# A change to a kernel

A Trainium2 kernel in raw Bass. Each change is traced through the code before it is run; then its result is given, and at the end why.

## The inputs

From the reference program:

~~~python
kernel_name = 'mk_adaln_ffn_d2_seqx_r2_8f540e'
~~~

The reference program's inputs, by name, type and shape:

~~~text
x: float32 [4, 1024, 1024]
fside_BxSxS_0: float32 [4, 1024, 1024]
cond_512: float32 [4, 256]
L0_cond_w: float32 [1024]
L0_cond_u: float32 [1024]
L0_ffn_weight: float32 [1024, 1024]
L0_ffn_scale_weight: float32 [1024]
L0_ffn_bias: float32 [1024]
L1_cond_w: float32 [1024]
L1_cond_u: float32 [1024]
L1_ffn_norm_w: float32 [1024]
L1_ffn_router_w: float32 [32, 1024]
L1_ffn_w1: float32 [32, 1024, 1024]
L1_ffn_w2: float32 [32, 512, 1024]
L1_ffn_sg: float32 [1024, 1024]
L1_ffn_su: float32 [1024, 1024]
L1_ffn_sd: float32 [1024, 1024]
~~~

## The kernel

This version passes the check below. Parts that the changes do not touch are left out, as marked.

~~~python
import concourse.bass as bass
from concourse import mybir
from contextlib import ExitStack
import numpy as np
BATCH, SEQ, CH, COND = 4, 1024, 1024, 256
EXPERTS, TOPK, INNER = 32, 4, 512
SHARED = 1024
P = 128
CB = CH // P
TOK = BATCH * SEQ
TT = TOK // P
BLOCKS = BATCH * CB
HALF = SEQ // 2
HT = HALF // P
HALVES = TOK // HALF
PIECE = CB * P
FILLS_PER_UNIT = 8
UNITS_PER_HALF = BLOCKS // HALVES
STEPS = FILLS_PER_UNIT * UNITS_PER_HALF
ROUTED_TILES = TOK * TOPK // P + EXPERTS
SLOT_TILES = ROUTED_TILES + 2
PUT_FILLS = 2
PUTS = 4
GROUPS = 6
GC = CB * 2 * INNER // 4
def step_l(o):
    return 0 if o == 0 else 2 * o - 1
def step_d(o):
    return 2 * o + 2 if o < CB - 1 else 2 * CB - 1
def step_g(j):
    return 2 * CB + 2 * j
L_AT = {step_l(o): o for o in range(CB)}
FIRST_RANK = 2 * CB + 5
D_AT = {step_d(o): o for o in range(CB)}
def adaln_moe(nc, x_t, side_t, cond, w_all, u_all, lin_sb, norm_w, router_t, shared_w, expert_w, out):
    f32, f32r, bf16 = mybir.dt.float32, mybir.dt.float32r, mybir.dt.bfloat16
    i32, u32 = mybir.dt.int32, mybir.dt.uint32
    ALU, ACT, AX = mybir.AluOpType, mybir.ActivationFunctionType, mybir.AxisListType
    ds = bass.ds
    ratio_dram = nc.dram_tensor("ratio_dram", (BLOCKS * P, SEQ), f32).ap()
    gated_dram = nc.dram_tensor("gated_dram", (BLOCKS * P, SEQ), f32).ap()
    rows_dram = nc.dram_tensor("rows_dram", (TOK + P, CH), f32).ap()
    slots_dram = nc.dram_tensor("slots_dram", (SLOT_TILES * P, 4), i32).ap()
    ctx = ExitStack()
    with ctx:
        def sb(name, cols, dt=f32):
            return ctx.enter_context(nc.sbuf_tensor(name, [P, cols], dt))
        def sem(name):
            return ctx.enter_context(nc.semaphore(name))
        OP = CB * HALF
# ... lines 51 to 54 left out
        EW = GROUPS * GC
# ... lines 56 to 58 left out
        SCAN = 9 * SEQ
        work = sb("work", SCAN + 2 * PIECE + OP + 13 * HALF)
        K, X, EK, EKV, W, F, G, H, N = (work[:, i * SEQ:(i + 1) * SEQ] for i in range(9))
        piece_in = [work[:, SCAN + i * PIECE:SCAN + (i + 1) * PIECE] for i in range(2)]
        RES = work[:, SCAN + 2 * PIECE:SCAN + 2 * PIECE + OP]
        part0 = SCAN + 2 * PIECE + OP
        XL0, XL1, C10, C11, RL, Z, SQ, ZS, RS, OV, R, T, SG = (
            work[:, part0 + i * HALF:part0 + (i + 1) * HALF] for i in range(13))
# ... lines 67 to 74 left out
        RESET, LG, CAND, INCL = K, X, EK, H
        HOT = [EKV, W, F, G]
        chosen = N[:, 0:512].bitcast(bf16)
        small, rampf, rev, ramp128, ends = (N[:, 512 + i * 32:512 + (i + 1) * 32] for i in range(5))
        tops = N[:, 768:768 + TOPK * TT]
        EXP30 = float(np.exp(np.float32(30.0)))
        acc = sb("acc", TT * 33)
        rms = sb("rms", TT)
        GT = SLOT_TILES
        gains = acc[:, 0:2 * GT]
        decay = sb("decay", 2 * BLOCKS)
        uu = sb("uu", 2 * BLOCKS)
        ww = sb("ww", 2 * CB)
        lsb = sb("lsb", 2 * CB)
        nrm = sb("nrm", CB)
        rw = sb("rw", CB * EXPERTS)
        ident = sb("ident", P)
        ones = sb("ones", P)
        before = sb("before", P, bf16)
        allb = sb("allb", P, bf16)
        tf = sb("tf", BATCH)
        half_tf = sb("half_tf", BATCH)
        neg_gain = sb("neg_gain", BLOCKS)
        bounds = sb("bounds", EXPERTS + 1, i32)
        finals = sb("finals", EXPERTS, i32)
        row_idx = sb("row_idx", 1, i32)
        add_idx = sb("add_idx", 1, i32)
        ramp = sb("ramp", EXPERTS, i32)
        lsb_neg = sb("lsb_neg", CB)
        put_idx = sb("put_idx", PUTS * TOPK, i32)
        put_val = sb("put_val", PUTS * TOPK * 4, i32)
        ps = [ctx.enter_context(nc.psum_tensor(f"ps{i}", [P, 1024], f32)) for i in range(4)]
        bank = lambda i: ps[i // 2][:, (i % 2) * 512:(i % 2) * 512 + 512]
        Z_BANK, OUT_BANK, SUM_BANK, LOGIT_BANK = (bank(i) for i in range(4, 8))
        ps_cnt = ps[3]
        ps_h, ps_xt, ps_y = ps[0], ps[1], ps[2]
        ps_at = [ps[3][:, 0:256], ps[3][:, 512:768]]
        s = {}
        for name in (
            "k_in x_in ramp consts_in cond_in kc ek ekv euk w_diff h_fwd h_bwd h_sum h_all den g_ln g_inv nf nb "
            "n_sum wv_done num newton1 newton2 sig_steps sig_x gated gated_raw ratio ratio_out gated_out "
            "piece_hi piece_lo product read_out rl_in cl_in c_hi c_lo sig1_steps sig1 c1 z sq z_hi z_lo res "
            "z_tr sums z_copy z_out mean r_ln r_exp newton_r r_set scaled l_tr l_acc silu_steps silu_sig g_r "
            "g_silu a_hi_s a_lo_s o_tr o_copy o_out prep prep_act masks rt rt_act rt_mask rt_pe cnt_copy "
            "fill_set add_idx_set apart entry_ready put_set slots_in gains_set w_hi w_lo w1_read w2_read "
            "rows_in row_idx_set x_tr x_hi x_lo silu_done act_done a_tr a_hi a_lo y_hi y_lo y_out zero_set "
            "zero_out"
        ).split():
            s[name] = sem(name)
        ONE_AHEAD = (
            "o_tr o_copy o_out gated w_lo num ratio_out gated_out a_tr w1_read w2_read act_done x_lo y_lo y_hi"
        ).split()
        piece_sem = [sem(f"piece_in{i}") for i in range(2)]
        put_sem = [sem(f"put_out{i}") for i in range(PUTS)]
        puts_before = lambda q: 16 if q < PUT_FILLS else 0
        xl_sem = [sem(f"xl_in{i}") for i in range(2)]
        w_in = [sem(f"w_in{q}") for q in range(GROUPS)]
        block = ctx.enter_context(nc.Block())
        def apart(eng):
            eng.sem_inc(s["apart"], 1)
        def wait(eng, name, value):
            if not (isinstance(value, int) and value <= 0):
                eng.wait_ge(s[name], value)
        def before_all(h):
            return isinstance(h, int) and h < 0
        def final(h, which=HALVES - 1):
            return isinstance(h, int) and h == which
        def number(step, first):
            return L_AT[step] if first and step < 2 * CB else step - CB
        def products(h, first):
            return [(i, number(i, first)) for i in range(STEPS) if not (first and i in D_AT)]
        def x_added(h, o, first):
            return h * STEPS + (number(step_l(o), first) + 1)
        def summed(h, o):
            return (h + 1) * STEPS + ((o if final(h) else step_d(o)) - CB + 1)
        def scaled_gate(h, j):
            return h * STEPS + (CB + 2 * j + 1)
        def half_rows(h, o):
            return ds((h // 2 * CB + o) * P, P), ds(h % 2 * HALF, HALF)
        def split_piece_lo(eng, h, k):
            eng.wait_ge(s["piece_hi"], h * STEPS + (k + 1))
            eng.tensor_tensor(piece_lo[k % 2], piece_in[k % 2], piece_hi[k % 2].bitcast(f32),
                               ALU.subtract).then_inc(s["piece_lo"], 1)
        def gate_r(eng, h, j):
            eng.wait_ge(s["silu_steps"], (h * CB + j) * 2 + 1)
            eng.tensor_tensor(T, T, R, ALU.mult).then_inc(s["g_r"], 1)
        def gate_silu(eng, h, j):
            eng.wait_ge(s["silu_sig"], h * CB + (j + 1))
            eng.wait_ge(s["g_r"], h * CB + (j + 1))
            eng.tensor_tensor(T, T, SG, ALU.mult).then_inc(s["g_silu"], 1)
        def split_act_lo(eng, h, j):
            eng.wait_ge(s["a_hi_s"], h * CB + (j + 1))
            part = slice(j * HALF, (j + 1) * HALF)
            eng.tensor_tensor(alo_s[:, part], OV, ahi_s[:, part].bitcast(f32), ALU.subtract).then_inc(s["a_lo_s"], 1)
        def low_halves(eng, h, i, first, prev, next_):
            if prev and i == 0:
# ... lines 171 to 174 left out
            if not before_all(h):
                if any(i == a for a, _ in products(h, first)):
                    split_piece_lo(eng, h, number(i, first) + 1)
                for o in range(CB):
                    if i == step_l(o) + 3:
                        eng.wait_ge(s["z_hi"], h * CB + (o + 1))
                        part = slice(o * HALF, (o + 1) * HALF)
                        eng.tensor_tensor(zlo[:, part], Z, zhi[:, part].bitcast(f32), ALU.subtract).then_inc(s["z_lo"], 1)
                for j in range(CB - 1):
                    if i == step_g(j) + 2:
# ... lines 185 to 188 left out
            if next_:
                for c in range(CB):
                    if i == STEPS - CB + c:
                        eng.wait_ge(s["c_hi"], (h + 1) * CB + (c + 1))
                        part = slice(c * HALF, (c + 1) * HALF)
                        eng.tensor_tensor(clo[:, part], RL, chi[:, part].bitcast(f32), ALU.subtract).then_inc(s["c_lo"], 1)
        def expert_loop(eng, tile, last_tile):
            eng.wait_ge(s["gains_set"], 2)
            def group(e, last_tile):
                first = eng.value_load(bounds[0:1, ds(e, 1)], min_val=0, max_val=ROUTED_TILES)
                final = eng.value_load(finals[0:1, ds(e, 1)], min_val=0, max_val=ROUTED_TILES - 1)
                with eng.If(first < final):
                    with eng.Fori(first, final) as g:
                        tile(g, e)
                last_tile(final, e)
            with eng.Fori(0, EXPERTS - 1) as e:
                group(e, last_tile)
            group(EXPERTS - 1, tile)
        def with_halves(eng, unit, fill, tail, loop_q=UNITS_PER_HALF):
            nothing = lambda i: None
            with eng.Fori(0, 2 * UNITS_PER_HALF - 1) as u:
                unit(u, nothing, alone=True)
            unit(2 * UNITS_PER_HALF - 1, lambda i: fill(-1, STEPS - FILLS_PER_UNIT + i, first=False, prev=False, next_=True))
            for q in range(UNITS_PER_HALF):
                unit(2 * UNITS_PER_HALF + q, lambda i: fill(0, q * FILLS_PER_UNIT + i, first=True, prev=False, next_=True))
            with eng.Fori(1, HALVES - 2) as h:
                for q in range(UNITS_PER_HALF):
                    unit(h * UNITS_PER_HALF + (2 * UNITS_PER_HALF + q),
                         lambda i: fill(h, q * FILLS_PER_UNIT + i, first=False, prev=True, next_=True))
            for h in range(HALVES - 2, HALVES):
                for i in range(STEPS):
                    fill(h, i, first=False, prev=True, next_=h < HALVES - 1)
            tail()
        @block.sync
        def _(sp):
# ... lines 224 to 229 left out
            def load_side(u):
                wait(sp, "wv_done", 2 * u)
                sp.dma_start(K, side_t[ds(u % BLOCKS * P, P), :]).then_inc(s["k_in"], 16)
            def load_x(u):
                sp.wait_ge(s["gated"], u + 1)
                sp.dma_start(X, x_t[ds(u % BLOCKS * P, P), :]).then_inc(s["x_in"], 16)
            def load_piece(h, k, src):
                wait(sp, "piece_lo", h * STEPS + (k - 1))
                sp.dma_start(piece_in[k % 2], src).then_inc(piece_sem[k % 2], 16)
# ... lines 239 to 241 left out
            def fill(h, i, first, prev, next_):
                if not before_all(h) and any(i == a for a, _ in products(h, first)):
                    k = number(i, first)
                    ahead = k + 2
                    seq = dict(first_half if first else other)
                    if ahead in seq:
                        load_piece(h, ahead, seq[ahead])
                    elif next_:
                        load_piece(h, ahead, w_of(ahead - (STEPS - CB)))
                    else:
                        load_piece(h, ahead, w_of(step_d(ahead - (STEPS - CB))))
                if not before_all(h):
                    for o in range(CB):
                        rows, cols = half_rows(h, o)
                        if i == step_l(o):
                            wait(sp, "res", h * CB + (o - 1))
                            sp.dma_start(XL[o % 2], x_t[rows, cols]).then_inc(xl_sem[o % 2], 16)
                        if i == (0, 2)[o] if o < 2 else i == step_l(o):
                            wait(sp, "c1", h * CB + o)
                            sp.wait_ge(s["c_lo"], (h + 1) * CB)
                            if o == 0:
                                sp.wait_ge(s["ratio_out"], (h // 2 + 1) * CB * 16 + 1)
                            sp.dma_start(RL, ratio_dram[rows, cols]).then_inc(s["rl_in"], 16)
                        if i == step_l(o) + 4:
                            sp.wait_ge(s["z_copy"], h * CB + (o + 1))
                            to = rows_dram[ds(h * HALF, HALF), o * P:(o + 1) * P].rearrange("(t p) c -> p t c", p=P)
                            sp.dma_start(to, ZS.rearrange("p (t c) -> p t c", c=P)).then_inc(s["z_out"], 16)
                        if prev and i == step_d(o) + 3:
                            store_out(h - 1, o)
                if final(h, HALVES - 2) and i == 2:
                    store_zeros()
                if next_:
                    for c in range(CB):
                        if i == STEPS - CB + c:
                            rows, cols = half_rows(h + 1, c)
                            if c == 0:
                                wait(sp, "c1", h * CB + CB)
                            wait(sp, "c_lo", (h + 1) * CB + c)
                            sp.wait_ge(s["gated_out"], (((h + 1) // 2) * CB + (c + 1)) * 16 + 1)
                            sp.dma_start(RL, gated_dram[rows, cols]).then_inc(s["cl_in"], 16)
            def store_zeros():
                sp.wait_ge(s["zero_set"], 1)
                sp.dma_start(rows_dram[TOK:TOK + P, :], K).then_inc(s["zero_out"], 16)
            def store_out(h, o):
                sp.wait_ge(s["o_copy"], h * CB + (o + 2))
                to = out[ds(h * HALF, HALF), o * P:(o + 1) * P].rearrange("(t p) c -> p t c", p=P)
                sp.dma_start(to, RS.rearrange("p (t c) -> p t c", c=P)).then_inc(s["o_out"], 16)
            def unit(u, fill, alone=False):
                fill(0)
                fill(1)
                fill(2)
                fill(3)
                sp.wait_ge(s["gated"], u + 2)
                sp.dma_start(gated_dram[ds(u * P, P), :], N).then_inc(s["gated_out"], 16)
                load_x(u + 1)
                fill(4)
                fill(5)
                load_side(u + 1)
                fill(6)
                fill(7)
                sp.wait_ge(s["ratio"], u + 1)
                sp.dma_start(ratio_dram[ds(u * P, P), :], N).then_inc(s["ratio_out"], 16)
            def tail():
                for o in range(CB):
                    if o + 2 < CB:
                        load_piece(HALVES, o + 2 - CB, w_of(step_d(o + 2)))
                    if o:
                        store_out(HALVES - 1, o - 1)
                store_out(HALVES - 1, CB - 1)
            sp.wait_ge(s["prep"], 1)
            load_side(0)
            load_x(0)
            for k, src in first_half[:2]:
                load_piece(0, k, src)
            with_halves(sp, unit, fill, tail)
            def load_weights(j):
                for q in range(GROUPS):
                    sp.wait_ge(s["w_lo"], j * GROUPS + q - (GROUPS - 2))
                    sp.dma_start(stage[:, q * GC:(q + 1) * GC],
                                 expert_w[ds((j * GROUPS + q) * P, P), :]).then_inc(w_in[q], 16)
            sp.wait_ge(s["entry_ready"], 1)
            sp.wait_ge(s["read_out"], HALVES * STEPS)
# ... lines 324 to 334 left out
        def _(pool):
# ... lines 336 to 342 left out
            pool.affine_select(out=before[:, :], in_=before[:, :], compare_op=ALU.is_gt, fill=0.0,
                               base=0, pattern=[[1, P]], channel_multiplier=-1).then_inc(s["masks"], 1)
            pool.iota(ramp[:, :], pattern=[[1, EXPERTS]], base=0, channel_multiplier=0).then_inc(s["ramp"], 1)
            def gather_rows(g):
                pool.tensor_copy(row_idx[:, :], slots[:, ds(g * 4, 1)]).then_inc(s["row_idx_set"], 1)
                pool.wait_ge(s["row_idx_set"], g + 1)
                apart(pool)
                pool.indirect_dma_start(hx, None, rows_dram[:, :],
                                        bass.IndirectOffsetOnAxis(row_idx[:, :].bitcast(u32), 0)).then_inc(s["rows_in"], 16)
            def await_y(g):
                pool.wait_ge(s["y_hi"], g + 2)
                pool.wait_ge(s["y_lo"], g + 2)
                pool.wait_ge(s["y_out"], 16 * (g + 1))
            def put_entries(t, par):
# ... lines 357 to 360 left out
                t = t * PUTS + par
                pool.tensor_copy(idx, where[:, ds(t * TOPK, TOPK)]).then_inc(s["put_set"], 1)
                pool.tensor_copy(val, entry[:, ds(t * TOPK * 4, TOPK * 4)]).then_inc(s["put_set"], 1)
                pool.wait_ge(s["put_set"], 2 * t + 2)
                for k in range(TOPK):
                    apart(pool)
                    pool.indirect_dma_start(slots_dram[:, :], bass.IndirectOffsetOnAxis(idx[:, k:k + 1].bitcast(u32), 0),
                                            val[:, 4 * k:4 * k + 4], None).then_inc(put_sem[par], 16)
            def empty_slots():
                pool.wait_ge(s["res"], HALVES * CB)
                pool.iota(entry.rearrange("p (t k w) -> p t k w", k=TOPK, w=4)[:, :, :, 0],
                          pattern=[[P, TT], [0, TOPK]], base=0, channel_multiplier=1).then_inc(s["ramp"], 1)
                pool.memset(slots, 0).then_inc(s["fill_set"], 1)
                pool.wait_ge(s["fill_set"], 1)
# ... lines 375 to 381 left out
                        .then_inc(put_sem[q], 16)
            def fill(h, i, first, prev, next_):
                if final(h) and i == FIRST_RANK + 1:
                    empty_slots()
                if final(h, HALVES - 2) and i == 2:
                    pool.wait_ge(s["zero_set"], 1)
                    pool.dma_start(out[TOK:TOK + P, :], K).then_inc(s["y_out"], 16)
                if not final(h) or i <= FIRST_RANK:
                    low_halves(pool, h, i, first, prev, next_)
            def unit(u, fill, alone=False):
                for i in range(FILLS_PER_UNIT):
                    fill(i)
                if alone:
                    pool.wait_ge(s["ek"], u + 1)
                    pool.tensor_tensor(EKV, EK, K, ALU.mult).then_inc(s["ekv"], 1)
                    for l in range(2):
                        pool.wait_ge(s["h_all"], u * 2 + l + 1)
                        pool.tensor_tensor(W, W, K, ALU.mult).then_inc(s["wv_done"], 1)
            split_piece_lo(pool, 0, 0)
            with_halves(pool, unit, fill, lambda: None)
            pool.wait_ge(s["entry_ready"], 1)
            for q in range(PUT_FILLS):
                pool.wait_ge(put_sem[q], 16)
            for par in range(PUTS):
                put_entries(0, par)
            with pool.Fori(1, TT // PUTS) as t:
                for par in range(PUTS):
                    put_entries(t, par)
            pool.wait_ge(s["zero_out"], 16)
            pool.wait_ge(s["z_out"], 16 * HALVES * CB)
            pool.wait_ge(s["o_out"], 16 * HALVES * CB + 1)
            pool.wait_ge(s["slots_in"], 16)
            gather_rows(0)
# ... lines 415 to 417 left out
            with pool.Fori(0, tiles) as g:
                pool.wait_ge(s["x_tr"], g + 2)
                gather_rows(g + 2)
                await_y(g)
                pool.tensor_copy(add_idx[:, :], slots[:, ds(g * 4, 1)]).then_inc(s["add_idx_set"], 1)
                pool.wait_ge(s["add_idx_set"], g + 1)
                apart(pool)
                pool.indirect_dma_start(out[:, :], bass.IndirectOffsetOnAxis(add_idx[:, :].bitcast(u32), 0),
                                        y, None, compute_op=ALU.add).then_inc(s["y_out"], 16)
            pool.wait_ge(s["rows_in"], (tiles + 2) * 16)
            pool.wait_ge(s["y_out"], (tiles + 1) * 16)
        @block.scalar
        def _(sc):
            sc.wait_ge(s["prep"], 1)
            sc.activation(tf[:, :], tf[:, :], ACT.Sigmoid).then_inc(s["prep_act"], 1)
            sc.wait_ge(s["cond_in"], 32)
            sc.activation(ww[:, :], ww[:, :], ACT.Exp).then_inc(s["prep_act"], 1)
            sc.wait_ge(s["prep_act"], 2)
            sc.activation(ww[:, :], ww[:, :], ACT.Exp, scale=-1.0).then_inc(s["prep_act"], 1)
            def sigmoid(place, src, steps, n, out_sem, bias=0.0):
                sc.activation(place, src, ACT.Exp, scale=-1.0, bias=bias).then_inc(s[steps], 1)
                sc.wait_ge(s[steps], n * 2 + 1)
                sc.activation(place, place, ACT.Ln, bias=ones[:, 0:1]).then_inc(s[steps], 1)
                sc.wait_ge(s[steps], n * 2 + 2)
                sc.activation(place, place, ACT.Exp, scale=-1.0).then_inc(s[out_sem], 1)
            def side_exp(u):
                sc.wait_ge(s["kc"], u + 1)
                sc.activation(EK, EK, ACT.Exp).then_inc(s["ek"], 1)
            def unit(u, fill, alone=False):
                fill(0)
                def euk(l):
                    sc.wait_ge(s["num"], u * 2 + l + 1)
                    apart(sc)
                    sc.activation(W, K, ACT.Exp, bias=uu[:, ds(u + l * BLOCKS, 1)]).then_inc(s["euk"], 1)
                def inverse(l):
                    sc.wait_ge(s["den"], u * 2 + l + 1)
                    sc.activation(G, H, ACT.Ln).then_inc(s["g_ln"], 1)
                    sc.wait_ge(s["g_ln"], u * 2 + l + 1)
                    sc.activation(G, G, ACT.Exp, scale=-1.0).then_inc(s["g_inv"], 1)
                euk(0)
                sc.wait_ge(s["x_in"], (u + 1) * 16)
                sigmoid(X, X, "sig_steps", u, "sig_x")
                fill(1)
                fill(2)
                inverse(0)
                fill(3)
                euk(1)
                fill(4)
                fill(5)
                fill(6)
                inverse(1)
                fill(7)
                side_exp(u + 1)
            def split_piece(h, k):
                wait(sc, "product", h * STEPS + (k - 1))
                n = (h * (STEPS // 2) + (k // 2 + 1)) * 16
                sc.wait_ge(piece_sem[k % 2], n)
                sc.activation(piece_hi[k % 2], piece_in[k % 2], ACT.Copy).then_inc(s["piece_hi"], 1)
            def silu(h, j):
                sc.wait_ge(s["read_out"], scaled_gate(h, j))
                wait(sc, "g_silu", h * CB + j)
                sigmoid(SG, T, "silu_steps", h * CB + j, "silu_sig")
            def act_hi(h, j):
                sc.wait_ge(s["read_out"], scaled_gate(h, j) + 1)
                if j == 0:
                    wait(sc, "product", h * STEPS + CB)
                sc.activation(ahi_s[:, j * HALF:(j + 1) * HALF], OV, ACT.Copy).then_inc(s["a_hi_s"], 1)
            def out_copy(h, o):
                sc.wait_ge(s["o_tr"], h * CB + (o + 2))
                sc.wait_ge(s["o_out"], (h * CB + o) * 16 + 1)
                sc.activation(RS, OUT_BANK, ACT.Copy).then_inc(s["o_copy"], 1)
            def fill(h, i, first, prev, next_):
                if not before_all(h):
                    if any(i == a for a, _ in products(h, first)):
                        split_piece(h, number(i, first) + 1)
                    for o in range(CB):
                        if prev and i == step_d(o) + 2:
                            out_copy(h - 1, o)
                        if i == step_l(o) + 3:
                            sc.wait_ge(s["z_tr"], h * CB + (o + 1))
                            wait(sc, "z_out", (h * CB + o) * 16)
                            sc.activation(ZS, Z_BANK, ACT.Copy).then_inc(s["z_copy"], 1)
                        if i == step_l(o) + 2:
                            sc.wait_ge(s["z"], h * CB + (o + 1))
                            part = slice(o * HALF, (o + 1) * HALF)
                            if o == 0:
                                wait(sc, "product", h * STEPS - CB)
                            sc.activation(zhi[:, part], Z, ACT.Copy).then_inc(s["z_hi"], 1)
                            wait(sc, "sums", h * CB + o)
                            sc.activation(SQ, C1[o % 2], ACT.Square).then_inc(s["sq"], 1)
                    for o in range(CB):
                        if i == step_l(o) + 1:
                            sc.wait_ge(s["read_out"], x_added(h, o, first))
                            wait(sc, "res", h * CB + (o - 1))
                            sigmoid(C1[o % 2], XL[o % 2], "sig1_steps", h * CB + o, "sig1", bias=lsb_neg[:, o:o + 1])
                    if i == 2 * CB:
                        sc.wait_ge(s["mean"], h + 1)
                        sc.activation(R, SQ, ACT.Ln).then_inc(s["r_ln"], 1)
                        sc.wait_ge(s["r_ln"], h + 1)
                        sc.activation(R, R, ACT.Exp, scale=-0.5).then_inc(s["r_exp"], 1)
                if prev and i == 0:
                    silu(h - 1, CB - 1)
                if prev and i == 1:
                    act_hi(h - 1, CB - 1)
                if not before_all(h):
                    for j in range(CB - 1):
                        if i == step_g(j) + 2:
                            silu(h, j)
                        if i == step_g(j) + 3:
                            act_hi(h, j)
                if next_:
                    for c in range(CB):
                        if i == STEPS - CB + c:
                            sc.wait_ge(s["cl_in"], ((h + 1) * CB + (c + 1)) * 16)
                            if c == 0 and not before_all(h):
                                sc.wait_ge(s["product"], h * STEPS + CB)
                            sc.activation(chi[:, c * HALF:(c + 1) * HALF], RL, ACT.Copy).then_inc(s["c_hi"], 1)
                if final(h) and i == FIRST_RANK:
                    sc.wait_ge(s["rt_mask"], 1)
                    sc.activation(tops, tops, ACT.Exp).then_inc(s["rt_act"], 1)
            def tail():
                silu(HALVES - 1, CB - 1)
                act_hi(HALVES - 1, CB - 1)
                for o in range(CB):
                    if o + 1 < CB:
                        split_piece(HALVES, o + 1 - CB)
                    if o:
                        out_copy(HALVES - 1, o - 1)
                out_copy(HALVES - 1, CB - 1)
            sc.wait_ge(s["consts_in"], 64)
            sc.wait_ge(s["masks"], 4)
            sc.activation(lsb_neg[:, :], lsb[:, CB:2 * CB], ACT.Copy, scale=-1.0).then_inc(s["prep_act"], 1)
            sc.wait_ge(s["prep_act"], 4)
            sc.preload_act_table_set("natural_log_exp_and_others")
            split_piece(0, 0)
            side_exp(0)
            with_halves(sc, unit, fill, tail)
            sc.wait_ge(s["entry_ready"], 1)
            sc.wait_ge(s["product"], HALVES * STEPS)
            sc.wait_ge(s["a_lo_s"], HALVES * CB)
            def split_x(g):
                sc.wait_ge(s["x_tr"], g + 1)
                sc.activation(xhi, ps_xt[:, :], ACT.Copy).then_inc(s["x_hi"], 1)
            def split_weights(j, q, g):
                sc.wait_ge(w_in[q], (j + 1) * 16)
                if g is not None:
                    sc.wait_ge(s["w1_read"] if q < 4 else s["w2_read"], g * 4 + (q - 2) if q < 4 else g * 2 + (q - 4))
                sc.activation(whi[:, q * GC:(q + 1) * GC], stage[:, q * GC:(q + 1) * GC],
                              ACT.Copy).then_inc(s["w_hi"], 1)
            def silu(g, a):
                sc.wait_ge(s["w1_read"], g * 4 + 2 * a + 3)
                sc.wait_ge(s["a_tr"], g * 2 + 1)
                apart(sc)
                sc.activation(act[:, a * 256:a * 256 + 256], ps_h[:, a * 512:a * 512 + 256], ACT.Silu,
                              scale=gains[:, ds(g + GT, 1)]).then_inc(s["silu_done"], 1)
            def split_act(g, a):
                sc.wait_ge(s["a_tr"], g * 2 + a + 2)
                sc.wait_ge(s["w2_read"], g * 2 + 1)
                sc.activation(ahi[:, a * 256:a * 256 + 256], ps_at[a], ACT.Copy).then_inc(s["a_hi"], 1)
            def weigh(g):
                sc.wait_ge(s["w2_read"], g * 2 + 3)
                sc.wait_ge(s["y_out"], (g + 1) * 16)
                apart(sc)
                sc.activation(y[:, 0:512], ps_y[:, 0:512], ACT.Copy, scale=gains[:, ds(g, 1)]).then_inc(s["y_hi"], 1)
            def tile(g, j):
                silu(g, 0)
                silu(g, 1)
                split_act(g, 0)
                split_act(g, 1)
                split_x(g + 1)
                weigh(g)
# ... lines 589 to 606 left out
        def _(ve):
            ve.wait_ge(s["cond_in"], 32)
            ve.reduce_sum(tf[:, :], work[:, 0:BATCH * COND].rearrange("p (b d) -> p b d", b=BATCH),
                          axis=AX.X).then_inc(s["prep"], 1)
            ve.wait_ge(s["prep_act"], 3)
            ve.tensor_scalar(half_tf[:, :], tf[:, :], 0.5, 0.5, ALU.mult, ALU.add).then_inc(s["prep"], 1)
            for b in range(BATCH):
                ve.tensor_scalar(neg_gain[:, b * CB:(b + 1) * CB], tf[:, b:b + 1].to_broadcast([P, CB]), -0.2, -0.8,
                                 ALU.mult, ALU.add).then_inc(s["prep"], 1)
            ve.wait_ge(s["prep"], 2 + BATCH)
            for l in range(2):
                for b in range(BATCH):
                    ve.tensor_scalar(decay[:, l * BLOCKS + b * CB:l * BLOCKS + (b + 1) * CB], ww[:, l * CB:(l + 1) * CB],
                                     half_tf[:, b:b + 1], None, ALU.mult).then_inc(s["prep"], 1)
            ve.wait_ge(s["prep"], 2 + 3 * BATCH)
            ve.wait_ge(s["consts_in"], 64)
            def clip(u):
                ve.wait_ge(s["k_in"], (u + 1) * 16)
                ve.tensor_scalar(EK, K, 30.0, None, ALU.min).then_inc(s["kc"], 1)
            def unit(u, fill, alone=False):
                fill(0)
                ve.wait_ge(s["ek"], u + 1)
                if not alone:
                    ve.tensor_tensor(EKV, EK, K, ALU.mult).then_inc(s["ekv"], 1)
                for l in range(2):
                    n = u * 2 + l
                    d = decay[:, ds(u + l * BLOCKS, 1)].to_broadcast([P, SEQ])
                    ve.tensor_tensor_scan(H, d, EK, 0.0, ALU.mult, ALU.add).then_inc(s["h_fwd"], 1)
                    ve.tensor_tensor_scan(G[:, ::-1], d, EK[:, ::-1], 0.0, ALU.mult, ALU.add).then_inc(s["h_bwd"], 1)
                    fill(4 * l + 1)
                    ve.wait_ge(s["euk"], n + 1)
                    ve.scalar_tensor_tensor(W, W, EXP30, EK, ALU.min, ALU.subtract).then_inc(s["w_diff"], 1)
                    ve.wait_ge(s["h_bwd"], n + 1)
                    ve.wait_ge(s["h_fwd"], n + 1)
                    ve.tensor_tensor(H, H, G, ALU.add).then_inc(s["h_sum"], 1)
                    ve.wait_ge(s["h_sum"], n + 1)
                    ve.wait_ge(s["w_diff"], n + 1)
                    ve.tensor_tensor(H, H, W, ALU.add).then_inc(s["h_all"], 1)
                    ve.wait_ge(s["h_all"], n + 1)
                    ve.tensor_scalar(H, H, 1e-8, None, ALU.max).then_inc(s["den"], 1)
                    if l == 0:
                        ve.wait_ge(s["ekv"], u + 1)
                    ve.tensor_tensor_scan(F, d, EKV, 0.0, ALU.mult, ALU.add).then_inc(s["nf"], 1)
                    if l == 0:
                        ve.wait_ge(s["ratio_out"], u * 16 + 1)
                    else:
                        ve.wait_ge(s["gated_out"], (u + 1) * 16 + 1)
                    ve.tensor_tensor_scan(N[:, ::-1], d, EKV[:, ::-1], 0.0, ALU.mult, ALU.add).then_inc(s["nb"], 1)
                    fill(4 * l + 2)
                    if not alone:
                        ve.tensor_tensor(W, W, K, ALU.mult).then_inc(s["wv_done"], 1)
                    ve.wait_ge(s["nf"], n + 1)
                    ve.wait_ge(s["nb"], n + 1)
                    ve.tensor_tensor(F, F, N, ALU.add).then_inc(s["n_sum"], 1)
                    ve.wait_ge(s["n_sum"], n + 1)
                    ve.wait_ge(s["wv_done"], n + 1)
                    ve.tensor_tensor(F, F, W, ALU.add).then_inc(s["num"], 1)
                    fill(4 * l + 3)
                    if l == 1:
                        clip(u + 1)
                    ve.wait_ge(s["g_inv"], n + 1)
                    ve.wait_ge(s["den"], n + 1)
                    ve.tensor_tensor(N, H, G, ALU.mult).then_inc(s["newton1"], 1)
                    ve.wait_ge(s["newton1"], n + 1)
                    ve.scalar_tensor_tensor(N, N, 2.0, G, ALU.subtract, ALU.mult).then_inc(s["newton2"], 1)
                    ve.wait_ge(s["newton2"], n + 1)
                    ve.wait_ge(s["num"], n + 2)
                    ve.scalar_tensor_tensor(N, F, neg_gain[:, ds(u, 1)], N, ALU.mult, ALU.mult)\
                        .then_inc(s["gated_raw"] if l == 0 else s["ratio"], 1)
                    if l == 0:
                        ve.wait_ge(s["gated_raw"], u + 1)
                        ve.wait_ge(s["sig_x"], u + 1)
                        ve.tensor_tensor(N, N, X, ALU.mult).then_inc(s["gated"], 1)
                        fill(4)
            steps = [0]
            def done(instruction):
                steps[0] += 1
                instruction.then_inc(s["rt"], 1)
                ve.wait_ge(s["rt"], steps[0])
# ... lines 686 to 710 left out
            def rank_early(portion):
                if portion == 0:
                    ve.wait_ge(s["ratio_out"], 16 * BLOCKS + 1)
                    ve.wait_ge(s["l_acc"], HALVES - 1)
                    done(ve.tensor_copy(rampf, ramp[:, :]))
# ... lines 716 to 723 left out
            def rank_end():
                done(ve.tensor_copy(small, tops[:, 0:TT]))
                ve.tensor_tensor(tops3, tops3, small.rearrange("p (o t) -> p o t", o=1).to_broadcast([P, TOPK, TT]),
                                 ALU.subtract).then_inc(s["rt_mask"], 1)
                done(ve.tensor_tensor(CAND, HOT[0], HOT[1], ALU.add))
                done(ve.tensor_tensor(CAND, CAND, HOT[2], ALU.add))
                ve.tensor_tensor(chosen, CAND, HOT[3], ALU.add).then_inc(s["rt_mask"], 1)
            def write_entries():
                ve.wait_ge(s["ramp"], 2)
                ve.wait_ge(s["rt_act"], 1)
                done(ve.reduce_sum(small, tops.rearrange("p (k t) -> p t k", k=TOPK), axis=AX.X))
                done(ve.reciprocal(small, small))
                done(ve.tensor_tensor(entry4[:, :, :, 1], tops.rearrange("p (k t) -> p t k", k=TOPK),
                                      small.rearrange("p (t o) -> p t o", o=1).to_broadcast([P, TT, TOPK]), ALU.mult))
                done(ve.tensor_copy(entry4[:, :, :, 2], rms[:, :].rearrange("p (t o) -> p t o", o=1).to_broadcast([P, TT, TOPK])))
                done(ve.memset(entry4[:, :, :, 3], 0.0))
            def count_before():
                ve.wait_ge(s["rt_pe"], 1)
                ve.tensor_copy(et(LG), ps_cnt[:, :].rearrange("p (t e) -> p e t", e=EXPERTS)).then_inc(s["cnt_copy"], 1)
                ve.wait_ge(s["cnt_copy"], 1)
                done(ve.tensor_tensor_scan(INCL, RESET, LG, 0.0, ALU.mult, ALU.add))
                done(ve.tensor_tensor(LG, INCL, LG, ALU.subtract))
# ... lines 746 to 759 left out
            def place_start():
                ve.wait_ge(s["rt_pe"], 2)
                done(ve.tensor_tensor(te(CAND), te(ps_cnt[:, :]), by_te(LG), ALU.add))
                done(ve.tensor_tensor(te(CAND), te(CAND), per_e(small), ALU.add))
            def place_choice(k):
                done(ve.tensor_tensor(INCL, HOT[k], CAND, ALU.mult))
                done(ve.reduce_sum(small, te(INCL), axis=AX.X))
                done(ve.tensor_copy(where.rearrange("p (t k) -> p t k", k=TOPK)[:, :, k], small))
                if k == TOPK - 1:
                    ve.memset(small, 0.0).then_inc(s["entry_ready"], 1)
            def route():
                ve.wait_ge(s["l_acc"], HALVES)
                rank(TT - HT, TT, list(range(TOPK)))
                rank_end()
                write_entries()
                count_before()
                set_bounds()
                place_start()
                for k in range(TOPK):
                    place_choice(k)
            def await_product(h, k):
                ve.wait_ge(s["product"], h * STEPS + (k + 1))
            def gate_scaled(h, j):
                k = CB + 2 * j
                await_product(h, k)
                wait(ve, "read_out", h * STEPS + (CB + 2 * j))
                ve.tensor_tensor(T, bank(k % 4), R, ALU.mult).then_inc(s["read_out"], 1)
            def gated_up(h, j):
                k = CB + 2 * j + 1
                await_product(h, k)
                ve.wait_ge(s["g_silu"], h * CB + (j + 1))
                wait(ve, "a_lo_s", h * CB + j)
                if j == 0:
                    ve.wait_ge(s["o_tr"], h * CB + 1)
                ve.tensor_tensor(OV, bank(k % 4), T, ALU.mult).then_inc(s["read_out"], 1)
            def down(h, o, k, hk):
                await_product(hk, k)
                if o == 0:
                    ve.wait_ge(s["a_lo_s"], (h + 1) * CB)
                ve.wait_ge(s["o_tr"], h * CB + (o + 1))
                ve.wait_ge(s["res"], h * CB + (o + 1))
                ve.tensor_tensor(OV, bank(k % 4), RES[:, o * HALF:(o + 1) * HALF], ALU.add).then_inc(s["read_out"], 1)
# ... lines 802 to 875 left out
            def tail():
                gate_scaled(HALVES - 1, CB - 1)
                gate_r(ve, HALVES - 1, CB - 1)
                gate_silu(ve, HALVES - 1, CB - 1)
                gated_up(HALVES - 1, CB - 1)
                split_act_lo(ve, HALVES - 1, CB - 1)
                for o in range(CB):
                    if o + 1 < CB:
                        split_piece_lo(ve, HALVES, o + 1 - CB)
                    down(HALVES - 1, o, o - CB, HALVES)
# ... lines 886 to 888 left out
            def split_x(g):
                ve.wait_ge(s["x_hi"], g + 1)
                ve.tensor_tensor(xlo, ps_xt[:, :], xhi.bitcast(f32), ALU.subtract).then_inc(s["x_lo"], 1)
            def split_weights(j, q):
                ve.wait_ge(s["w_hi"], j * GROUPS + q + 1)
                ve.tensor_tensor(wlo[:, q * GC:(q + 1) * GC], stage[:, q * GC:(q + 1) * GC],
                                 whi[:, q * GC:(q + 1) * GC].bitcast(f32), ALU.subtract).then_inc(s["w_lo"], 1)
            def gate_up(g, a):
                ve.wait_ge(s["silu_done"], g * 2 + a + 1)
                part = act[:, a * 256:a * 256 + 256]
                ve.scalar_tensor_tensor(part, ps_h[:, a * 512 + 256:a * 512 + 512], gains[:, ds(g + GT, 1)], part,
                                        ALU.mult, ALU.mult).then_inc(s["act_done"], 1)
            def split_act(g, a):
                ve.wait_ge(s["a_hi"], g * 2 + a + 1)
                ve.tensor_tensor(alo[:, a * 256:a * 256 + 256], ps_at[a], ahi[:, a * 256:a * 256 + 256].bitcast(f32),
                                 ALU.subtract).then_inc(s["a_lo"], 1)
            def weigh(g):
                ve.wait_ge(s["w2_read"], g * 2 + 3)
                ve.wait_ge(s["y_out"], (g + 1) * 16)
                ve.tensor_scalar(y[:, 512:1024], ps_y[:, 512:1024], gains[:, ds(g, 1)], None, ALU.mult).then_inc(s["y_lo"], 1)
            def tile(g, j):
                gate_up(g, 0)
                gate_up(g, 1)
                split_act(g, 0)
                split_act(g, 1)
                split_x(g + 1)
                weigh(g)
# ... lines 916 to 940 left out
            def product(h, k, hi, lo, ready, at):
                pe.wait_ge(s["piece_lo"], h * STEPS + (k + 1))
                wait(pe, "read_out", h * STEPS + (k - 3))
                for c in range(CB):
                    if ready:
                        pe.wait_ge(s[ready], at + (c + 1))
                    part = slice(c * HALF, (c + 1) * HALF)
                    for w, op in ((piece_hi, hi), (piece_hi, lo), (piece_lo, hi)):
                        last = pe.matmul(bank(k % 4), w[k % 2][:, c * P:(c + 1) * P], op[:, part],
                                         start=(c == 0 and w is piece_hi and op is hi), stop=(c == CB - 1 and w is piece_lo))
                last.then_inc(s["product"], 1)
# ... lines 952 to 965 left out
            def logits_by_token(h):
                pe.wait_ge(s["scaled"], h * 2 + 2)
                pe.wait_ge(s["z_copy"], h * CB + CB)
                for t in range(HT):
                    last = pe.transpose(Z_BANK[:, t * P:(t + 1) * P], Z[:, t * P:(t + 1) * P], ident[:, :])
                last.then_inc(s["l_tr"], 1)
            def out_by_token(h, o):
                pe.wait_ge(s["read_out"], summed(h, o))
                pe.wait_ge(s["o_copy"], h * CB + (o + 1))
                for t in range(HT):
                    last = pe.transpose(OUT_BANK[:, t * P:(t + 1) * P], OV[:, t * P:(t + 1) * P], ident[:, :])
                last.then_inc(s["o_tr"], 1)
            def count_chosen(before_each):
                if before_each:
                    pe.wait_ge(s["cnt_copy"], 1)
                else:
                    pe.wait_ge(s["rt_mask"], 2)
                for h in range(2):
                    last = pe.matmul(ps_cnt[:, h * 512:h * 512 + 512], (before if before_each else allb)[:, :],
                                     chosen[:, h * 512:h * 512 + 512], start=True, stop=True)
                last.then_inc(s["rt_pe"], 1)
# ... lines 987 to 1015 left out
            def transpose_x(g):
                pe.wait_ge(s["rows_in"], (g + 1) * 16)
                pe.wait_ge(s["x_lo"], g + 1)
                for c in range(CB):
                    last = pe.transpose(ps_xt[:, c * P:(c + 1) * P], hx[:, c * P:(c + 1) * P], ident[:, :])
                last.then_inc(s["x_tr"], 1)
            def transpose_act(g, a):
                pe.wait_ge(s["act_done"], g * 2 + a + 2)
                for i in range(2):
                    at = a * 256 + i * P
                    last = pe.transpose(ps_at[a][:, i * P:(i + 1) * P], act[:, at:at + P], ident[:, :])
                last.then_inc(s["a_tr"], 1)
# ... lines 1028 to 1058 left out
def kernel(x, fside_BxSxS_0, cond_512, L0_cond_w, L0_cond_u, L0_ffn_weight, L0_ffn_scale_weight, L0_ffn_bias,
# ... lines 1060 to 1075 left out
    arrays = {
# ... lines 1077 to 1080 left out
        "u_all": np.concatenate([np.tile(by_partition(u), (1, BATCH)) for u in (L0_cond_u, L1_cond_u)], 1),
# ... lines 1082 to 1089 left out
    ins = [nc.dram_tensor(k, v.shape, mybir.dt.from_np(v.dtype), kind="ExternalInput").ap() for k, v in arrays.items()]
    out = nc.dram_tensor("out", (TOK + P, CH), mybir.dt.float32, kind="ExternalOutput").ap()
# ... lines 1092 to 1095 left out
~~~

## The check

Each version is built for the chip and then run in the instruction-level simulator with its race detector on. The run must end, and the outputs must be finite and agree with the reference within bounds. A version can fail by a data race, a semaphore race, a deadlock, NaN or inf, wrong values, a read of memory that it has not written, or a refusal by the build. The simulator fills memory that was never written with NaN and refuses most reads of bytes that still belong to an earlier tile.

## Change 1, to the kernel above

~~~diff
--- before.py
+++ after.py
@@ -84,6 +84,8 @@
         gains = acc[:, 0:2 * GT]
         decay = sb("decay", 2 * BLOCKS)
         uu = sb("uu", 2 * BLOCKS)
+        open_part, past, edge, cap, low = (sb(name, 2 * BLOCKS) for name in ("open_part", "past", "edge", "cap", "low"))
+        edge_in = sb("edge_in", 2)
         ww = sb("ww", 2 * CB)
         lsb = sb("lsb", 2 * CB)
         nrm = sb("nrm", CB)
@@ -111,8 +113,8 @@
         ps_at = [ps[3][:, 0:256], ps[3][:, 512:768]]
         s = {}
         for name in (
-            "k_in x_in ramp consts_in cond_in kc ek ekv euk w_diff h_fwd h_bwd h_sum h_all den g_ln g_inv nf nb "
-            "n_sum wv_done num newton1 newton2 sig_steps sig_x gated gated_raw ratio ratio_out gated_out "
+            "k_in x_in ramp consts_in cond_in kc ek ekv euk h_fwd h_edge h_bwd h_all den g_ln g_inv nf n_edge nb "
+            "wv_done num newton1 newton2 sig_steps sig_x gated gated_raw ratio ratio_out gated_out "
             "piece_hi piece_lo product read_out rl_in cl_in c_hi c_lo sig1_steps sig1 c1 z sq z_hi z_lo res "
             "z_tr sums z_copy z_out mean r_ln r_exp newton_r r_set scaled l_tr l_acc silu_steps silu_sig g_r "
             "g_silu a_hi_s a_lo_s o_tr o_copy o_out prep prep_act masks rt rt_act rt_mask rt_pe cnt_copy "
@@ -122,7 +124,7 @@
         ).split():
             s[name] = sem(name)
         ONE_AHEAD = (
-            "o_tr o_copy o_out gated w_lo num ratio_out gated_out a_tr w1_read w2_read act_done x_lo y_lo y_hi"
+            "o_tr o_copy o_out gated w_lo num ratio ratio_out gated_out a_tr w1_read w2_read act_done x_lo y_lo y_hi"
         ).split()
         piece_sem = [sem(f"piece_in{i}") for i in range(2)]
         put_sem = [sem(f"put_out{i}") for i in range(PUTS)]
@@ -149,6 +151,7 @@
             return (h + 1) * STEPS + ((o if final(h) else step_d(o)) - CB + 1)
         def scaled_gate(h, j):
             return h * STEPS + (CB + 2 * j + 1)
+        PREP = 2 + 3 * BATCH
         def half_rows(h, o):
             return ds((h // 2 * CB + o) * P, P), ds(h % 2 * HALF, HALF)
         def split_piece_lo(eng, h, k):
@@ -299,7 +302,7 @@
                 load_side(u + 1)
                 fill(6)
                 fill(7)
-                sp.wait_ge(s["ratio"], u + 1)
+                sp.wait_ge(s["ratio"], u + 2)
                 sp.dma_start(ratio_dram[ds(u * P, P), :], N).then_inc(s["ratio_out"], 16)
             def tail():
                 for o in range(CB):
@@ -391,12 +394,6 @@
             def unit(u, fill, alone=False):
                 for i in range(FILLS_PER_UNIT):
                     fill(i)
-                if alone:
-                    pool.wait_ge(s["ek"], u + 1)
-                    pool.tensor_tensor(EKV, EK, K, ALU.mult).then_inc(s["ekv"], 1)
-                    for l in range(2):
-                        pool.wait_ge(s["h_all"], u * 2 + l + 1)
-                        pool.tensor_tensor(W, W, K, ALU.mult).then_inc(s["wv_done"], 1)
             split_piece_lo(pool, 0, 0)
             with_halves(pool, unit, fill, lambda: None)
             pool.wait_ge(s["entry_ready"], 1)
@@ -549,6 +546,9 @@
             sc.activation(lsb_neg[:, :], lsb[:, CB:2 * CB], ACT.Copy, scale=-1.0).then_inc(s["prep_act"], 1)
             sc.wait_ge(s["prep_act"], 4)
             sc.preload_act_table_set("natural_log_exp_and_others")
+            sc.wait_ge(s["prep"], PREP + 3)
+            sc.activation(past[:, :], open_part[:, :], ACT.Ln).then_inc(s["prep_act"], 1)
+            sc.wait_ge(s["prep"], PREP + 8)
             split_piece(0, 0)
             side_exp(0)
             with_halves(sc, unit, fill, tail)
@@ -618,52 +618,66 @@
                 for b in range(BATCH):
                     ve.tensor_scalar(decay[:, l * BLOCKS + b * CB:l * BLOCKS + (b + 1) * CB], ww[:, l * CB:(l + 1) * CB],
                                      half_tf[:, b:b + 1], None, ALU.mult).then_inc(s["prep"], 1)
-            ve.wait_ge(s["prep"], 2 + 3 * BATCH)
+            ve.wait_ge(s["prep"], PREP)
             ve.wait_ge(s["consts_in"], 64)
+            ve.tensor_scalar(open_part[:, :], decay[:, :], -1.0, 1.0, ALU.mult, ALU.add).then_inc(s["prep"], 1)
+            ve.wait_ge(s["prep"], PREP + 1)
+            ve.scalar_tensor_tensor(open_part[:, :], decay[:, :], 1.0, open_part[:, :], ALU.add, ALU.mult).then_inc(s["prep"], 1)
+            ve.wait_ge(s["prep"], PREP + 2)
+            ve.tensor_scalar(open_part[:, :], open_part[:, :], 1e-12, None, ALU.max).then_inc(s["prep"], 1)
+            ve.wait_ge(s["prep"], PREP + 3)
+            ve.reciprocal(low[:, :], open_part[:, :]).then_inc(s["prep"], 1)
+            ve.wait_ge(s["prep"], PREP + 4)
+            ve.tensor_tensor(edge[:, :], low[:, :], decay[:, :], ALU.mult).then_inc(s["prep"], 1)
+            ve.tensor_scalar(cap[:, :], low[:, :], EXP30, None, ALU.mult).then_inc(s["prep"], 1)
+            ve.wait_ge(s["prep"], PREP + 6)
+            ve.tensor_scalar(low[:, :], low[:, :], 1e-8, None, ALU.mult).then_inc(s["prep"], 1)
+            ve.wait_ge(s["prep_act"], 5)
+            ve.tensor_tensor(uu[:, :], uu[:, :], past[:, :], ALU.subtract).then_inc(s["prep"], 1)
+            ve.wait_ge(s["prep"], PREP + 8)
             def clip(u):
                 ve.wait_ge(s["k_in"], (u + 1) * 16)
                 ve.tensor_scalar(EK, K, 30.0, None, ALU.min).then_inc(s["kc"], 1)
             def unit(u, fill, alone=False):
                 fill(0)
                 ve.wait_ge(s["ek"], u + 1)
-                if not alone:
-                    ve.tensor_tensor(EKV, EK, K, ALU.mult).then_inc(s["ekv"], 1)
+                ve.tensor_tensor(EKV, EK, K, ALU.mult).then_inc(s["ekv"], 1)
+                ve.wait_ge(s["ratio"], u + 1)
                 for l in range(2):
                     n = u * 2 + l
-                    d = decay[:, ds(u + l * BLOCKS, 1)].to_broadcast([P, SEQ])
-                    ve.tensor_tensor_scan(H, d, EK, 0.0, ALU.mult, ALU.add).then_inc(s["h_fwd"], 1)
-                    ve.tensor_tensor_scan(G[:, ::-1], d, EK[:, ::-1], 0.0, ALU.mult, ALU.add).then_inc(s["h_bwd"], 1)
+                    at = ds(u + l * BLOCKS, 1)
+                    d = decay[:, at].to_broadcast([P, SEQ])
+                    ve.tensor_tensor_scan(F, d, EK, 0.0, ALU.mult, ALU.add).then_inc(s["h_fwd"], 1)
+                    ve.wait_ge(s["h_fwd"], n + 1)
+                    ve.tensor_scalar(edge_in[:, 0:1], F[:, SEQ - 1:SEQ], edge[:, at], None, ALU.mult).then_inc(s["h_edge"], 1)
+                    ve.wait_ge(s["h_edge"], n + 1)
+                    ve.tensor_tensor_scan(H[:, ::-1], d, F[:, ::-1], edge_in[:, 0:1], ALU.mult, ALU.add).then_inc(s["h_bwd"], 1)
                     fill(4 * l + 1)
                     ve.wait_ge(s["euk"], n + 1)
-                    ve.scalar_tensor_tensor(W, W, EXP30, EK, ALU.min, ALU.subtract).then_inc(s["w_diff"], 1)
                     ve.wait_ge(s["h_bwd"], n + 1)
-                    ve.wait_ge(s["h_fwd"], n + 1)
-                    ve.tensor_tensor(H, H, G, ALU.add).then_inc(s["h_sum"], 1)
-                    ve.wait_ge(s["h_sum"], n + 1)
-                    ve.wait_ge(s["w_diff"], n + 1)
-                    ve.tensor_tensor(H, H, W, ALU.add).then_inc(s["h_all"], 1)
+                    ve.scalar_tensor_tensor(H, W, cap[:, at], H, ALU.min, ALU.add).then_inc(s["h_all"], 1)
                     ve.wait_ge(s["h_all"], n + 1)
-                    ve.tensor_scalar(H, H, 1e-8, None, ALU.max).then_inc(s["den"], 1)
+                    ve.tensor_scalar(H, H, low[:, at], None, ALU.max).then_inc(s["den"], 1)
                     if l == 0:
                         ve.wait_ge(s["ekv"], u + 1)
                     ve.tensor_tensor_scan(F, d, EKV, 0.0, ALU.mult, ALU.add).then_inc(s["nf"], 1)
+                    ve.wait_ge(s["nf"], n + 1)
+                    ve.tensor_scalar(edge_in[:, 1:2], F[:, SEQ - 1:SEQ], edge[:, at], None, ALU.mult).then_inc(s["n_edge"], 1)
                     if l == 0:
                         ve.wait_ge(s["ratio_out"], u * 16 + 1)
                     else:
                         ve.wait_ge(s["gated_out"], (u + 1) * 16 + 1)
-                    ve.tensor_tensor_scan(N[:, ::-1], d, EKV[:, ::-1], 0.0, ALU.mult, ALU.add).then_inc(s["nb"], 1)
+                    ve.wait_ge(s["n_edge"], n + 1)
+                    ve.tensor_tensor_scan(N[:, ::-1], d, F[:, ::-1], edge_in[:, 1:2], ALU.mult, ALU.add).then_inc(s["nb"], 1)
                     fill(4 * l + 2)
-                    if not alone:
-                        ve.tensor_tensor(W, W, K, ALU.mult).then_inc(s["wv_done"], 1)
-                    ve.wait_ge(s["nf"], n + 1)
+                    ve.scalar_tensor_tensor(W, W, cap[:, at], K, ALU.min, ALU.mult).then_inc(s["wv_done"], 1)
                     ve.wait_ge(s["nb"], n + 1)
-                    ve.tensor_tensor(F, F, N, ALU.add).then_inc(s["n_sum"], 1)
-                    ve.wait_ge(s["n_sum"], n + 1)
                     ve.wait_ge(s["wv_done"], n + 1)
-                    ve.tensor_tensor(F, F, W, ALU.add).then_inc(s["num"], 1)
+                    ve.tensor_tensor(F, N, W, ALU.add).then_inc(s["num"], 1)
                     fill(4 * l + 3)
                     if l == 1:
                         clip(u + 1)
+                    ve.wait_ge(s["num"], n + 2)
                     ve.wait_ge(s["g_inv"], n + 1)
                     ve.wait_ge(s["den"], n + 1)
                     ve.tensor_tensor(N, H, G, ALU.mult).then_inc(s["newton1"], 1)
~~~

### Trace

1. The diff, in order.
 - New SBUF: `open_part`, `past`, `edge`, `cap`, `low` (`2 * BLOCKS` = 64 columns each) and `edge_in` (2 columns).
 - Semaphores `w_diff`, `h_sum`, `n_sum` go; `h_edge`, `n_edge` come. `ratio` joins `ONE_AHEAD`. `PREP = 2 + 3 * BATCH` = 14.
 - SP waits `ratio` at `u + 2`.
 - Pool's `alone` block (`ekv`, `wv_done`) goes.
 - ScalarE gains an `ACT.Ln` into `past` and two waits on `prep`.
 - VectorE gains eight setup instructions and now rewrites `uu`.
 - The unit body: F takes the forward scan, H the backward scan over F seeded from `edge_in`; `cap` and `low` replace constants; Pool's work moves to VectorE; a wait on `num` moves ahead of newton1.

2. Is the algebra the same? The old denominator is fwd + bwd − EK + min(W, e^30), that is the sum of d^|i−j|·EK_j plus the capped W. A backward scan over the forward scan F gives that two-sided sum divided by (1 − d²), provided the state entering at index SEQ is the continued tail: d·F_last·(1 + d² + …) = F_last·d/(1 − d²). `edge` is `low * decay` with `low` = 1/open_part and open_part = (1 − d)(1 + d). The match is exact. W becomes exp(K + uu − ln open), that is W/open; `cap` is e^30/open and the floor 1e-8/open. The old numerator F + N + (W − EK)·K equals the two-sided EKV sum plus W·K, and the new `F = N + W` is that over open. Both sides carry 1/open, so the ratio is unchanged.

3. Range: open_part is clamped to 1e-12, so `cap` stays near 1e25 and sums near 1e28, within fp32. Sums of positive terms lose no relative accuracy. For d near 1, 1 − d is taken before the product, so cancellation does not enter.

4. Setup counts. `prep` reaches 1 + 1 + 4 + 8 = 14 = PREP. Then open_part gives 15, 16, 17, reciprocal 18, `edge` and `cap` 19 and 20, `low` 21, `uu` 22 = PREP + 8. Each dependent read has its wait: reciprocal after PREP + 3, `edge` and `cap` after PREP + 4, in-place `low` after PREP + 6, so both readers of the old `low` are done. `prep_act`: sigmoid, two exps, `lsb_neg` make 4, the Ln makes 5, and VectorE waits for 5 before reading `past`.

5. Can the two engines block each other here? ScalarE needs PREP + 3, which VectorE reaches with `prep_act` 3 and `consts_in` 64; VectorE needs 5, which ScalarE reaches after PREP + 3. No cycle. The Ln comes after `preload_act_table_set("natural_log_exp_and_others")`, and the Trainium skill's page on activation LUTs says that set has both exp and ln. `uu` is read by euk only after ScalarE's PREP + 8. The load of `uu` is among left-out lines; the old ScalarE code read it behind `consts_in` 64, and VectorE waits for that too.

6. `ratio` with one ahead. VectorE at u = 0 waits for 1, met by the initial increment; at u = 1 for 2, met by unit 0's final instruction; at u = 31 for 32. SP waits u + 2, that is unit u's own increment. The lines that raise the `ONE_AHEAD` names are left out, but the list is the mechanism and `gated` uses it identically. No other printed line waits on `ratio`.

7. F now is written early: does anything still read it? At l = 0 the last reader is the previous unit's `ratio` instruction, closed by `ve.wait_ge(s["ratio"], u + 1)`. At l = 1 it is l = 0's final product, closed by the wait on `gated_raw`. The nf scan overwrites F after `h_bwd` and `h_edge` were waited for. The num write of F comes after `nb`, and `n_edge` was waited for before nb. These waits matter, since each puts a write of F after an earlier read of it.

8. H: the backward scan overwrites it. VectorE's newton1 read is closed by `newton1`; ScalarE's Ln read by `g_inv`. In the unit body G is no longer written by VectorE; ScalarE writes it after `den` of this n, which VectorE issues after waiting for the earlier `newton2`. Ordered.

9. N: newton1 writes N while num may still read it. The old `n_sum` wait covered that kind of read; the new `ve.wait_ge(s["num"], n + 2)` ahead of newton1 covers this one (num has one ahead, so n + 2 is this n). The nb write still waits for `ratio_out` or `gated_out`.

10. W and K. h_all reads W, waited for through `h_all`; wv_done rewrites it in place and is waited for before num; euk for the next n waits on num. load_side(u + 1) waits for `wv_done` 2u + 2, the second l, by which time EKV (ekv waited at l = 0) and both euk reads of K are over.

11. clip(u + 1) overwrites EK: its readers on VectorE are the forward scans (each waited by `h_fwd`) and the EKV product (`ekv`). EKV is rewritten after nf was waited for through `wait_ge(s["nf"], n + 1)`. With Pool's block gone, no other engine writes EKV or W here except euk.

12. `edge_in`: column 0 is written, `h_edge` waited, then read by the scan, whose `h_bwd` is waited before the next write. Column 1 likewise through `n_edge` and `nb`. Every byte is written before its read.

13. Operands. The scan seed is a `[P, 1]` pointer; the skill's VectorE page names a `tensor_tensor_scan` with a pointer scalar. `cap[:, at]`, `low[:, at]`, `edge[:, at]` are fp32 `[P, 1]` with a register offset, as `neg_gain[:, ds(u, 1)]` is. All start at partition 0.

14. Pool's loop over the first 15 units now has an empty body. Nothing printed shows that the builder refuses one. Pool then reaches its fills earlier, and those wait on their own semaphores (`low_halves` is partly left out).

15. Growth is 1288 bytes per partition; the full total cannot be formed, as several buffers are on left-out lines. One semaphore fewer is used.

16. No step produced a fault. The riskiest new access is the forward scan into F at a unit's start, closed by `ve.wait_ge(s["ratio"], u + 1)`; next is newton1 over N, closed by the moved wait on `num`. What remains open is space and the empty Pool loop. The forecast is a pass.

Verdict before the run: it passes the check (chance of passing: 84 in 100).

### Result

The version passed the check. It also gave the right result on a Trainium2 chip.

## Why change 1 passed

A near version failed with a data race:

~~~text
RaceCondition: Single-core race (core 0)
WRITE(work) without proper synchronization with prior op READ(work) which is DVE instruction #52, but this WRITE is only synchronized with DVE instructions through #51.
[cut]
~~~

From that version to this one:

~~~diff
--- before.py
+++ after.py
@@ -125,5 +125,5 @@
             s[name] = sem(name)
         ONE_AHEAD = (
-            "o_tr o_copy o_out gated w_lo num ratio_out gated_out a_tr w1_read w2_read act_done x_lo y_lo y_hi"
+            "o_tr o_copy o_out gated w_lo num ratio ratio_out gated_out a_tr w1_read w2_read act_done x_lo y_lo y_hi"
         ).split()
         piece_sem = [sem(f"piece_in{i}") for i in range(2)]
@@ -303,5 +303,5 @@
                 fill(6)
                 fill(7)
-                sp.wait_ge(s["ratio"], u + 1)
+                sp.wait_ge(s["ratio"], u + 2)
                 sp.dma_start(ratio_dram[ds(u * P, P), :], N).then_inc(s["ratio_out"], 16)
             def tail():
@@ -643,4 +643,5 @@
                 ve.wait_ge(s["ek"], u + 1)
                 ve.tensor_tensor(EKV, EK, K, ALU.mult).then_inc(s["ekv"], 1)
+                ve.wait_ge(s["ratio"], u + 1)
                 for l in range(2):
                     n = u * 2 + l
~~~

The easiest place to break is the new forward scan into F, `ve.tensor_tensor_scan(F, d, EK, 0.0, ALU.mult, ALU.add)`, at the start of each unit. Before the change that scan wrote H, and F was first written by the EKV scan, later in the unit. Now F is overwritten while the previous unit's last instruction, the one that increments `ratio` and reads F, may still be running. Issue order on VectorE does not settle this: the Trainium skill's VectorE page says the drain does not make a same-engine read-after-write safe, and the near version's message shows that the checker wants a semaphore for this write after a read as well.

`ve.wait_ge(s["ratio"], u + 1)` ahead of the `l` loop closes it. `ratio` joins `ONE_AHEAD`, so unit 0 passes and unit u waits for unit u − 1; SP's wait becomes `u + 2` to match.

The near version lacks exactly these lines. Its message names a WRITE of `work` against a READ by DVE #52, synchronised only through #51. Counting printed VectorE instructions from 1, with 22 of setup and one for `clip(0)`, #51 is unit 0's second newton2 and #52 its `ratio` instruction. The write is then likely unit 1's scan into F; the message does not name it, and `clip(0)`'s call is in left-out lines. That the message's rule decides the simulator case is certain. The passing version also gave the right result on a chip.

The trace in hindsight. Step 7 decided it: it named the previous unit's `ratio` instruction as F's last reader and quoted the wait that closes it; step 6 checked the counts. The near run fits that cause.

Step 14 is false in "first 15 units": `eng.Fori(0, 2 * UNITS_PER_HALF - 1)` with `UNITS_PER_HALF` = 32 // 8 = 4 gives 7. Steps 1 and 16 are false in "moves ahead of newton1" and "moved wait": the `num` wait is added, and the later one before the final product stays.

The result settles the doubts left open in steps 14 to 16, the empty Pool loop and space. Step 5 on the load of `uu` and step 6 on how `ONE_AHEAD` is raised rested on left-out lines.

To carry over. When a change makes a loop body write a buffer earlier than before, find that buffer's last reader in the previous trip, on the same engine too, and check that a wait that covers that read (here with its one-ahead count) or, for a reader on the same engine, an explicit drain stands before the new write.
